# A change to a kernel

A Trainium2 kernel in raw Bass. Each change is traced through the code before it is run; then its result is given, and at the end why.

## The inputs

The reference program's inputs, by name, type and shape:

~~~text
x: float32 [16, 128, 256]
ctx_1024: float32 [16, 128, 256]
g_xattn: float32 [1]
g_ffn: float32 [1]
L0_ffn_router_w: float32 [256, 8]
L0_ffn_w1: float32 [8, 256, 1024]
L0_ffn_b1: float32 [8, 1024]
L0_ffn_w2: float32 [8, 1024, 256]
L0_ffn_b2: float32 [8, 256]
~~~

## The kernel

This version passes the check below. Parts that the changes do not touch are left out, as marked.

~~~python
import math
from contextlib import ExitStack
import numpy as np
import concourse.bass as bass
from concourse import mybir
ALU = mybir.AluOpType
ACT = mybir.ActivationFunctionType
AX = mybir.AxisListType
F32 = mybir.dt.float32
BF16 = mybir.dt.bfloat16
I32 = mybir.dt.int32
U32 = mybir.dt.uint32
P = 128
B, S, D = 16, 128, 256
HEADS, HD = 16, 16
E, H, TOPK = 8, 1024, 2
TOKENS = B * S
DC = D // P
HC = H // P
UNITS = TOKENS * TOPK // P + E - 1
PAIRS = (UNITS - E) // 2
SINGLES = max(E, UNITS - 2 * PAIRS)
TILES = PAIRS + SINGLES
UNITS_RUN = 2 * PAIRS + SINGLES
TCOLS = UNITS_RUN + UNITS_RUN % 2
ROWS = 2 * P
EPS = 1e-5
SLOTS = 4
HOT = 4
HOTS = TOPK * B // HOT
SPARE = P
CQ, SQ, CK, SK = 0, D, 2 * D, 3 * D
IDENT = 4 * D
CAUSAL = IDENT + P
IOTA = CAUSAL + P
# ... lines 36 to 38 left out
NCONST = BELOW8 + E
IDENT_B, BEFORE_B, ONES_B, NCONST_B = 0, P, 2 * P, 3 * P
# ... lines 41 to 67 left out
def swapped(ap):
    return ap.rearrange("p (a b) -> p a b", b=2)[:, :, ::-1]
def pairs(ap):
    return ap.rearrange("p (a b) -> p a b", b=2)
def build(nc, x, ctx, gates, router_w, w1, b1, w2, b2, const, const_b, out):
    with ExitStack() as stack:
        def sb(name, shape, dt):
            return stack.enter_context(nc.sbuf_tensor(name, shape, dt))
        def psum(name, shape, dt=F32):
            return stack.enter_context(nc.psum_tensor(name, shape, dt))
        def sem(name):
            return stack.enter_context(nc.semaphore(name))
        def sem2(name):
            return [sem(f"{name}{par}") for par in range(2)]
# ... lines 82 to 85 left out
        normed_dram = nc.dram_tensor("normed_rows", [TOKENS, 2 * D], BF16, kind="Internal").ap()
        cst = sb("cst", [P, NCONST], F32)
        cstb = sb("cstb", [P, NCONST_B], BF16)
        gate = sb("gate", [P, 2], F32)
# ... lines 90 to 93 left out
        w1s = sb("w1s", [P, E * 2 * DC * H], BF16)
        w2s = sb("w2s", [P, E * 2 * HC * D], BF16)
        raw = sb("raw", [P, 4 * H], F32)
        raw1 = [raw[:, par * H:(par + 1) * H] for par in range(2)]
# ... lines 98 to 102 left out
        xin = [seq_in[:, s * D:(s + 1) * D] for s in range(SLOTS)]
# ... lines 104 to 106 left out
        mean1, mean2 = moments[:, 0, :], moments[:, 1, :]
        veps = sb("veps", [P, 2], F32)
        rstd = sb("rstd", [P, 2], F32)
        rotary = sb("rotary", [P, 5 * D], F32)
        xn, turn, kturn, qrot, krot = (rotary[:, n * D:(n + 1) * D] for n in range(5))
        ksplit = sb("ksplit", [P, HEADS, 4, HD], BF16)
# ... lines 113 to 116 left out
        smask = [masked[:, 4 * j * P:4 * (j + 1) * P].rearrange("p (g n) -> p g n", g=4) for j in range(4)]
        halves = masked[:, 0:NCONST_B]
        stats2 = sb("stats2", [P, 6], F32)
        x2n = sb("x2n", [P, D], F32)
        x2split = [sb(f"x2split{s}", [P, 2 * D], BF16) for s in range(SLOTS)]
        x2T = sb("x2T", [P, DC, P], F32)
        outT = sb("outT", [P, 4 * P], F32)
        logits = sb("logits", [P, B * E], F32)
        others = sb("others", [P, B * E], F32)
        ties = sb("ties", [P, B * E], F32)
# ... lines 127 to 167 left out
        rows_in = [seq_in[:, 2 * p * D:2 * (p + 1) * D].bitcast(BF16).rearrange("p (h d) -> p h d", h=2)
                   for p in range(2)]
        rowsT = [rotary[:, 2 * p * D:2 * (p + 1) * D].bitcast(BF16).rearrange("p (s c n) -> p s c n", s=2, c=DC)
                 for p in range(2)]
        gelu_even = sb("gelu_even", [P, 2, HC, ROWS], BF16)
# ... lines 173 to 184 left out
        bank = [psum(f"bank{n}", [P, 512]) for n in range(8)]
        sc_ps = bank[0:4]
        kT_ps = bank[4][:, :].bitcast(BF16)
        qT_ps = bank[5][:, :].bitcast(BF16)
        outT_ps = bank[0]
        o_ps = bank[6]
        r_ps = bank[7]
        logit_ps = r_ps[:, D:D + E]
        rank_ps = bank[0]
        table_ps = bank[1]
# ... lines 195 to 200 left out
        halves_in = sem("halves_in")
        xc_in, raw_in = [sem(f"xc_in{s}") for s in range(SLOTS)], sem2("raw_in")
        stats1_ok, mean1_ok, stats2_ok, mean2_ok = sem("stats1_ok"), sem("mean1_ok"), sem("stats2_ok"), sem("mean2_ok")
        veps_ok, rstd_ok = sem("veps_ok"), sem("rstd_ok")
        kterms, krot_ok, khi_ok, k_ok = sem("kterms"), sem("krot_ok"), sem("khi_ok"), sem("k_ok")
        xn_ok, qterms, qrot_ok, qhi_ok, q_ok = sem("xn_ok"), sem("qterms"), sem("qrot_ok"), sem("qhi_ok"), sem("q_ok")
        kT_made, qT_made, kT_ok, qT_ok = sem("kT_made"), sem("qT_made"), sem("kT_ok"), sem("qT_ok")
        score_made = sem("score_made")
        s0_ok, copied, selected = sem("s0_ok"), sem("copied"), sem("selected")
        pads_set, outT_made, outT_ok, out_made = sem("pads_set"), sem("outT_made"), sem("outT_ok"), sem("out_made")
        x1_ok = sem("x1_ok")
        x1_out, x2_out = sem2("x1_out"), sem2("x2_out")
        x2n_ok, x2hi_ok, x2lo_ok = sem("x2n_ok"), sem("x2hi_ok"), sem("x2lo_ok")
        x2T_made, x2T_ok, logit_made, logit_ok = sem("x2T_made"), sem("x2T_ok"), sem("logit_made"), sem("logit_ok")
        w1hi_ok, w1lo_ok, w2hi_ok, w2lo_ok = sem("w1hi_ok"), sem("w1lo_ok"), sem("w2hi_ok"), sem("w2lo_ok")
        route_step, chosen_ok, rank_made = sem("route_step"), sem("chosen_ok"), sem("rank_made")
        gap_ok, ratio_ok = sem("gap_ok"), sem("ratio_ok")
# ... lines 218 to 226 left out
        def over_sequences(step):
            def run(eng):
                for n in range(-2, 2):
                    step(0, n)
                with eng.Fori(0, B // SLOTS - 1) as i:
                    for n in range(2, 2 + SLOTS):
                        step(i, n)
                for n in range(B - 2, B + 2):
                    step(0, n)
            return run
        def real(i, n):
            return not isinstance(i, int) or 0 <= n < B
        def num(i, n):
            return SLOTS * i + n
        def half_num(i, n):
            return SLOTS // 2 * i + n // 2
        def w1_at(i, n):
            return half_num(i, n) * (2 * DC * H) + n % 2 * H
        def w2_at(i, n):
            return half_num(i, n) * (2 * HC * D) + n % 2 * H
        def twice(ap):
            return ap.rearrange("p (h d) -> p h d", d=HD).unsqueeze(2).to_broadcast([P, HEADS, 2, HD])
        def own(eng, sem, value):
            if not isinstance(value, int):
                value = eng.lower_val(value)
            eng.wait_ge(const_in, 48)
            eng.wait_ge(sem, value)
        def shift(tile, by):
            t, k, par, one = tile
            return t + by, k + (par + by) // 2, (par + by) % 2, (t + by >= PAIRS if isinstance(t, int) else one)
        def tile_exists(tile):
            return not isinstance(tile[0], int) or 0 <= tile[0] < TILES
        def parts(tile):
            t, k, par, one = tile
            if one:
                return [(t + PAIRS, (par + PAIRS) % 2, k + (par + PAIRS) // 2)]
            return [(2 * t, 0, t), (2 * t + 1, 1, t)]
        def units_through(tile):
            return parts(tile)[-1][0] + 1
        def units_of_parity_through(tile):
            t, k, par, one = tile
            return k + 1 + (PAIRS + 1 - par) // 2 if one else 2 * (k + 1)
        def over_tiles(eng, step, at_bounds=lambda: None):
            def peeled(first, last):
                for t in range(first, last):
                    step((t, t // 2, t % 2, t >= PAIRS))
            def looped(first, last, one):
                at_bounds()
                with eng.Fori(first // 2, last // 2) as i:
                    step((2 * i, i, 0, one))
                    step((2 * i + 1, i, 1, one))
                at_bounds()
# ... lines 279 to 287 left out
        def _(sp):
            def load_seq(i, n):
                rows = bass.ds(num(i, n) * P, P)
                sp.dma_start(xin[n % SLOTS], x_rows[rows, :]).then_inc(xc_in[n % SLOTS], 16)
                sp.dma_start(cin[n % SLOTS], ctx_rows[rows, :]).then_inc(xc_in[n % SLOTS], 16)
            def load_raw(i, n):
                sp.dma_start(raw1[n % 2], w1_rows[bass.ds(num(i, n) * P, P), :]).then_inc(raw_in[n % 2], 16)
                sp.dma_start(raw2[n % 2].rearrange("p (c d) -> p c d", c=4),
                             w2_rows[bass.ds(num(i, n) * 4 * P, 4 * P), :].rearrange("(c p) d -> p c d", p=P)
                             ).then_inc(raw_in[n % 2], 16)
            load_seq(0, 0)
            sp.dma_start(cst[:, :], const).then_inc(const_in, 16)
            sp.dma_start(halves[:, :], const_b).then_inc(halves_in, 16)
            sp.dma_start(gate[:, :], gates.to_broadcast([P, 2])).then_inc(gates_in, 16)
            sp.dma_start(rw[:, :, :], router_w.rearrange("(c p) e -> p c e", p=P)).then_inc(const_in, 16)
            sp.dma_start(b1c[:, :], b1).then_inc(const_in, 16)
# ... lines 304 to 310 left out
            def step(i, n):
                if real(i, n - 2):
                    if real(i, n + 2):
                        sp.wait_ge(x2n_ok, num(i, n - 1))
                        sp.wait_ge(x1_out[n % 2], 16 * half_num(i, n))
                        load_seq(i, n + 2)
                    sp.wait_ge(x2lo_ok, num(i, n - 1))
                    sp.dma_start(normed_dram[bass.ds(num(i, n - 2) * P, P), :],
                                 x2split[(n - 2) % SLOTS][:, :]).then_inc(x2_out[n % 2], 16)
                if real(i, n - 1):
                    sp.wait_ge(x1_ok, num(i, n))
                    sp.dma_start(out[bass.ds(num(i, n - 1) * P, P), :],
                                 xin[(n - 1) % SLOTS]).then_inc(x1_out[(n - 1) % 2], 16)
                    if real(i, n + 1):
                        if real(i, n - 2):
                            sp.wait_ge(x2_out[n % 2], 16 * half_num(i, n))
                        sp.wait_ge(w1lo_ok, num(i, n))
                        sp.wait_ge(w2lo_ok, num(i, n))
                        load_raw(i, n + 1)
            over_sequences(step)(sp)
            sp.wait_ge(hot_used, HOTS // 2)
            sp.dma_start(b2bc, b2.to_broadcast([P, E * D])).then_inc(b2_in, 16)
            sp.wait_ge(scattered[0], 16 * ((UNITS_RUN + 1) // 2))
            sp.wait_ge(scattered[1], 16 * (UNITS_RUN // 2))
        @block.gpsimd
        def _(pool):
            pool.memset(zero_rows[:, :], 0.0).then_inc(zeros_set, 1)
            pool.memset(context[:, :, D:D + HD], 0.0).then_inc(pads_set, 1)
            pool.memset(minus_half[:, :], -0.5).then_inc(half_set, 1)
            pool.wait_ge(half_set, 1)
            def inverse_roots(i, n):
                one, two = real(i, n + 2), real(i, n - 1)
                columns = slice(0 if one else 1, 2 if two else 1)
                if one:
                    own(pool, mean1_ok, num(i, n + 3))
                if two:
                    own(pool, mean2_ok, num(i, n))
                pool.tensor_scalar(veps[:, columns], moments[:, columns, 1], EPS, None, ALU.add).then_inc(veps_ok, 1)
                pool.wait_ge(veps_ok, num(i, n + 3))
                pool.tensor_tensor(rstd[:, columns], veps[:, columns], minus_half[:, columns],
                                   ALU.pow).then_inc(rstd_ok, 1)
            def select(i, n, j):
                own(pool, copied, 3 * num(i, n) + j)
                pool.affine_select(out=smask[j], in_=smask[j], compare_op=ALU.is_ge, fill=0.0, base=0,
                                   pattern=[[0, 4], [1, P]], channel_multiplier=-1).then_inc(selected, 1)
            def step(i, n):
                if real(i, n):
                    select(i, n, 1)
                    select(i, n, 2)
                if real(i, n + 2) or real(i, n - 1):
                    inverse_roots(i, n)
                if real(i, n):
                    select(i, n, 3)
                if real(i, n + 2):
                    pool.wait_ge(khi_ok, num(i, n + 3))
                    pool.tensor_tensor(ksplit[:, :, 1::2, :], twice(krot), ksplit[:, :, 0::2, :],
                                       ALU.subtract).then_inc(k_ok, 1)
                if real(i, n):
                    pool.wait_ge(w2hi_ok, num(i, n + 1))
                    at = w2_at(i, n)
                    pool.tensor_tensor(w2s[:, bass.ds(at + HC * D, H)], raw2[n % 2], w2s[:, bass.ds(at, H)],
                                       ALU.subtract).then_inc(w2lo_ok, 1)
            over_sequences(step)(pool)
            def gather(tile):
                par = tile[2]
                for half, (unit, _, _) in enumerate(parts(tile)):
                    pool.tensor_copy(gather_now[par][half][:, :],
                                     gather_row[:, bass.ds(unit, 1)]).then_inc(gather_set, 1)
                    own(pool, gather_set, unit + 1)
                    pool.indirect_dma_start(
                        out=rows_in[par][:, half, :], out_offset=None, in_=normed_dram,
                        in_offset=bass.IndirectOffsetOnAxis(ap=gather_now[par][half][:, :], axis=0),
                        bounds_check=TOKENS - 1).then_inc(gathered[par], 16)
            for c in range(HOTS):
                pool.wait_ge(tile_eq_ok, c + 1)
                pool.tensor_tensor(tile_hot[c][:, :, 1, :], tile_eq[c % 2],
                                   weight[:, c * HOT:(c + 1) * HOT].unsqueeze(2).to_broadcast([P, HOT, TCOLS]),
                                   ALU.mult).then_inc(weight_hot_ok, 1)
            pool.wait_ge(slots_ok, 2)
            for par in range(2):
                pool.wait_ge(x2_out[par], 16 * (B // 2))
                pool.wait_ge(x1_out[par], 16 * (B // 2))
            pool.wait_ge(zeros_out, 16)
            start = (0, 0, 0, False)
            gather(start)
            gather(shift(start, 1))
            pool.wait_ge(rowsT_made, 1)
            gather(shift(start, 2))
            def step_c(tile):
                if tile_exists(shift(tile, 3)):
                    pool.wait_ge(rowsT_made, tile[0] + 2)
                    gather(shift(tile, 3))
                for unit, side, k in parts(tile):
                    pool.tensor_copy(scatter_now[side][:, :],
                                     scatter_row[:, bass.ds(unit, 1)]).then_inc(scatter_set, 1)
                    own(pool, scatter_set, unit + 1)
                    pool.wait_ge(yout_ok, unit + 1)
                    own(pool, scattered[1 - side], 16 * (k + side))
                    pool.indirect_dma_start(
                        out=out, out_offset=bass.IndirectOffsetOnAxis(ap=scatter_now[side][:, :], axis=0),
                        in_=yout[side], in_offset=None, bounds_check=TOKENS + SPARE - 1,
                        compute_op=ALU.add).then_inc(scattered[side], 16)
            over_tiles(pool, step_c)
        @block.scalar
        def _(act):
            act.wait_ge(gates_in, 16)
            nc.scalar.activation(gate[:, :], gate[:, :], ACT.Tanh).then_inc(gates_ready, 1)
            act.wait_ge(halves_in, 16)
            nc.scalar.copy(cstb[:, :], halves[:, :]).then_inc(halves_ok, 1)
            def step(i, n):
                if real(i, n - 1):
                    act.wait_ge(outT_made, num(i, n))
                    if real(i, n - 2):
                        act.wait_ge(out_made, num(i, n - 1))
                    nc.scalar.copy(outT[:, :], outT_ps[:, :]).then_inc(outT_ok, 1)
                if real(i, n):
                    for j in range(1, 4):
                        act.wait_ge(score_made, 4 * num(i, n) + j)
                        nc.scalar.copy(smask[j], sc_ps[j][:, :]).then_inc(copied, 1)
                if real(i, n - 2):
                    act.wait_ge(x2T_made, num(i, n - 1))
                    nc.scalar.copy(x2T[:, :, :], r_ps[:, 0:D]).then_inc(x2T_ok, 1)
                if real(i, n + 1):
                    act.wait_ge(kT_made, num(i, n + 2))
                    nc.scalar.copy(kT[:, :, :], kT_ps[:, 0:8 * P]).then_inc(kT_ok, 1)
                    act.wait_ge(qT_made, num(i, n + 2))
                    nc.scalar.copy(qT[:, :, :], qT_ps[:, 0:8 * P]).then_inc(qT_ok, 1)
                if real(i, n):
                    act.wait_ge(raw_in[n % 2], 32 * (half_num(i, n) + 1))
                    nc.scalar.copy(w2s[:, bass.ds(w2_at(i, n), H)], raw2[n % 2]).then_inc(w2hi_ok, 1)
                if real(i, n + 2):
                    act.wait_ge(krot_ok, num(i, n + 3))
                    nc.scalar.copy(ksplit[:, :, 0::2, :], twice(krot)).then_inc(khi_ok, 1)
                if real(i, n):
                    nc.scalar.copy(w1s[:, bass.ds(w1_at(i, n), H)], raw1[n % 2]).then_inc(w1hi_ok, 1)
                if real(i, n - 1):
                    act.wait_ge(x2n_ok, num(i, n))
                    nc.scalar.copy(x2split[(n - 1) % SLOTS][:, 0:D], x2n[:, :]).then_inc(x2hi_ok, 1)
                if real(i, n + 2):
                    act.wait_ge(qrot_ok, num(i, n + 3))
                    nc.scalar.copy(qsplit[:, :, 0:2, :], twice(qrot)).then_inc(qhi_ok, 1)
            over_sequences(step)(act)
            act.wait_ge(gap_ok, 1)
            nc.scalar.activation(ratio[:, :], gap[:, :], ACT.Exp).then_inc(ratio_ok, 1)
            act.wait_ge(experts_ok, 1)
            act.wait_ge(w1lo_ok, B)
            act.wait_ge(w2lo_ok, B)
            def step_c(tile):
                t, one = tile[0], tile[3]
                n = P if one else ROWS
                e = act.value_load(tile_expert[0:1, bass.ds(t, 1)], min_val=0, max_val=E - 1)
                for pair in range(4):
                    act.wait_ge(h_made, 4 * t + pair + 1)
                    if tile_exists(shift(tile, -1)):
                        act.wait_ge(glo_ok, 4 * t + pair - 3)
                    for c in (2 * pair, 2 * pair + 1):
                        last = nc.scalar.activation(act32[:, c * ROWS:c * ROWS + n],
                                                    h_ps[pair][:, c % 2 * ROWS:c % 2 * ROWS + n],
                                                    ACT.Gelu, bias=b1c[:, bass.ds(e * HC + c, 1)])
                    last.then_inc(gelu_ok, 1)
            over_tiles(act, step_c)
        @block.vector
        def _(dve):
            dve.wait_ge(const_in, 48)
            dve.wait_ge(gates_ready, 1)
            def stats_first(i, n):
                dve.wait_ge(xc_in[n % SLOTS], 32 * (i + n // SLOTS + 1))
                nc.vector.bn_stats(stats[:, :], xin[n % SLOTS]).then_inc(stats1_ok, 1)
            def moments_first(i, n):
                own(dve, stats1_ok, num(i, n + 1))
                nc.vector.bn_aggr(mean1, stats[:, :]).then_inc(mean1_ok, 1)
            def stats_second(i, n):
                dve.wait_ge(x1_ok, num(i, n + 1))
                nc.vector.bn_stats(stats2[:, :], xin[n % SLOTS]).then_inc(stats2_ok, 1)
            def moments_second(i, n):
                own(dve, stats2_ok, num(i, n + 1))
                nc.vector.bn_aggr(mean2, stats2[:, :]).then_inc(mean2_ok, 1)
            def rotary_k_terms(i, n):
                s = n % SLOTS
                nc.vector.tensor_tensor(krot, cin[s], cst[:, CK:CK + D], ALU.mult).then_inc(kterms, 1)
                nc.vector.tensor_tensor(pairs(kturn), swapped(cin[s]), pairs(cst[:, SK:SK + D]),
                                        ALU.mult).then_inc(kterms, 1)
            def rotary_k(i, n):
                dve.wait_ge(kterms, 2 * num(i, n + 1))
                nc.vector.tensor_tensor(krot, krot, kturn, ALU.add).then_inc(krot_ok, 1)
            def prepare_q(i, n):
                s = n % SLOTS
                dve.wait_ge(rstd_ok, num(i, n + 1))
                nc.vector.tensor_scalar(xn, xin[s], mean1[:, 0:1], rstd[:, 0:1],
                                        ALU.subtract, ALU.mult).then_inc(xn_ok, 1)
                dve.wait_ge(xn_ok, num(i, n + 1))
                nc.vector.tensor_tensor(qrot, xn, cst[:, CQ:CQ + D], ALU.mult).then_inc(qterms, 1)
                nc.vector.tensor_tensor(pairs(turn), swapped(xn), pairs(cst[:, SQ:SQ + D]),
                                        ALU.mult).then_inc(qterms, 1)
                dve.wait_ge(qterms, 2 * num(i, n + 1))
                nc.vector.tensor_tensor(qrot, qrot, turn, ALU.add).then_inc(qrot_ok, 1)
            def split_q(i, n):
                dve.wait_ge(qhi_ok, num(i, n + 1))
                nc.vector.tensor_tensor(qsplit[:, :, 2:4, :], twice(qrot), qsplit[:, :, 0:2, :],
                                        ALU.subtract).then_inc(q_ok, 1)
            def step(i, n):
                last = (n - 1) % SLOTS
                if real(i, n + 2):
                    stats_first(i, n + 2)
                    if real(i, n + 1):
                        dve.wait_ge(k_ok, num(i, n + 2))
                    rotary_k_terms(i, n + 2)
                    moments_first(i, n + 2)
                    rotary_k(i, n + 2)
                if real(i, n - 1):
                    dve.wait_ge(out_made, num(i, n))
                    by_head = xin[last].rearrange("p (h d) -> p h d", d=HD)
                    nc.vector.scalar_tensor_tensor(
                        out=by_head, in0=o_ps[:, :].rearrange("p (h d) -> p h d", d=32)[:, :, 0:HD],
                        scalar=gate[:, 0:1], in1=by_head, op0=ALU.mult, op1=ALU.add).then_inc(x1_ok, 1)
                    stats_second(i, n - 1)
                if real(i, n):
                    dve.wait_ge(score_made, 4 * num(i, n) + 4)
                    nc.vector.tensor_tensor(smask[0], sc_ps[0][:, :].rearrange("p (g n) -> p g n", g=4),
                                            cst[:, CAUSAL:CAUSAL + P].unsqueeze(1).to_broadcast([P, 4, P]),
                                            ALU.mult).then_inc(s0_ok, 1)
                if real(i, n - 1):
                    moments_second(i, n - 1)
                if real(i, n - 1):
                    dve.wait_ge(w1hi_ok, num(i, n))
                    at = w1_at(i, n - 1)
                    nc.vector.tensor_tensor(w1s[:, bass.ds(at + DC * H, H)], raw1[(n - 1) % 2], w1s[:, bass.ds(at, H)],
                                            ALU.subtract).then_inc(w1lo_ok, 1)
                if real(i, n - 2):
                    dve.wait_ge(logit_made, num(i, n - 1))
                    nc.vector.tensor_copy(logits[:, bass.ds(num(i, n - 2) * E, E)],
                                          logit_ps).then_inc(logit_ok, 1)
                if real(i, n - 1):
                    dve.wait_ge(rstd_ok, num(i, n + 3))
                    if real(i, n - 2):
                        dve.wait_ge(x2T_made, num(i, n - 1))
                    nc.vector.tensor_scalar(x2n[:, :], xin[last], mean2[:, 0:1], rstd[:, 1:2],
                                            ALU.subtract, ALU.mult).then_inc(x2n_ok, 1)
                if real(i, n + 2):
                    prepare_q(i, n + 2)
                if real(i, n - 1):
                    dve.wait_ge(x2hi_ok, num(i, n))
                    nc.vector.tensor_tensor(x2split[last][:, D:2 * D], x2n[:, :], x2split[last][:, 0:D],
                                            ALU.subtract).then_inc(x2lo_ok, 1)
                if real(i, n + 2):
                    split_q(i, n + 2)
            over_sequences(step)(dve)
            steps = 0
            def then(ins):
                nonlocal steps
                steps += 1
                ins.then_inc(route_step, 1)
                dve.wait_ge(route_step, steps)
            def by_sequence(ap):
                return ap.rearrange("p (b e) -> p b e", e=E)
            def over_experts(ap):
                return ap.unsqueeze(2).to_broadcast([P, B, E])
            below8 = cst[:, BELOW8:BELOW8 + E].unsqueeze(1).to_broadcast([P, B, E])
            dve.wait_ge(logit_ok, B)
            for choice in range(TOPK):
                left = logits if choice == 0 else others
                then(nc.vector.tensor_reduce(best[:, choice, :], by_sequence(left[:, :]), AX.X, ALU.max))
                then(nc.vector.tensor_tensor(by_sequence(ties[:, :]), by_sequence(left[:, :]),
                                             over_experts(best[:, choice, :]), ALU.is_equal))
                then(nc.vector.tensor_tensor(by_sequence(ties[:, :]), by_sequence(ties[:, :]), below8, ALU.mult))
                then(nc.vector.tensor_reduce(first[:, :], by_sequence(ties[:, :]), AX.X, ALU.min))
                then(nc.vector.tensor_tensor(onehot[:, choice, :, :], below8, over_experts(first[:, :]),
                                             ALU.is_equal))
                if choice == 0:
                    then(nc.vector.scalar_tensor_tensor(
                        out=others[:, :], in0=onehot[:, 0, :, :].rearrange("p b e -> p (b e)"), scalar=-3e38,
                        in1=logits[:, :], op0=ALU.mult, op1=ALU.add))
            nc.vector.tensor_tensor(gap[:, :], best[:, 1, :], best[:, 0, :], ALU.subtract).then_inc(gap_ok, 1)
            nc.vector.memset(chosen[:, B, :], 0.0).then_inc(chosen_ok, 1)
            nc.vector.tensor_tensor(chosen[:, 0:B, :], onehot[:, 0, :, :], onehot[:, 1, :, :],
                                    ALU.add).then_inc(chosen_ok, 1)
            dve.wait_ge(ratio_ok, 1)
            then(nc.vector.tensor_scalar(total[:, :], ratio[:, :], 1.0, None, ALU.add))
            then(nc.vector.reciprocal(inverse[:, :], total[:, :]))
            then(nc.vector.tensor_scalar(weight[:, 0:B], inverse[:, :], gate[:, 1:2], None, ALU.mult))
            then(nc.vector.tensor_tensor(weight[:, B:2 * B], weight[:, 0:B], ratio[:, :], ALU.mult))
            dve.wait_ge(rank_made, 1)
            then(nc.vector.tensor_scalar(count_i[:, :], rank_ps[:, B * E:(B + 1) * E], float(P - 1), None, ALU.add))
            nc.vector.tensor_scalar(parts_i[:, 0, :], count_i[:, :], 7, None, ALU.arith_shift_right)
            then(nc.vector.tensor_scalar(parts_i[:, 1, :], count_i[:, :], 8, None, ALU.arith_shift_right))
            then(nc.vector.tensor_copy(parts_f[:, :, :], parts_i[:, :, :]))
            then(nc.vector.tensor_tensor_scan(pair_end[:, :], twos, twos, 0.0, ALU.add, ALU.bypass))
            then(nc.vector.tensor_tensor(pair_start[:, :], pair_end[:, :], twos, ALU.subtract))
            then(nc.vector.tensor_scalar(pair_end[:, :], pair_end[:, :], float(PAIRS), None, ALU.min))
            then(nc.vector.tensor_scalar(pair_start[:, :], pair_start[:, :], float(PAIRS), None, ALU.min))
            then(nc.vector.tensor_tensor(paired[:, :], pair_end[:, :], pair_start[:, :], ALU.subtract))
            nc.vector.tensor_scalar(wide_base[:, :], pair_start[:, :], float(ROWS), None, ALU.mult)
            nc.vector.tensor_scalar(wide_rows[:, :], paired[:, :], float(ROWS), None, ALU.mult)
            then(nc.vector.scalar_tensor_tensor(out=single[:, :], in0=paired[:, :], scalar=-2.0, in1=units,
                                                op0=ALU.mult, op1=ALU.add))
            then(nc.vector.tensor_tensor_scan(single_end[:, :], single[:, :], single[:, :], 0.0, ALU.add, ALU.bypass))
            then(nc.vector.tensor_tensor(single_start[:, :], single_end[:, :], single[:, :], ALU.subtract))
            then(nc.vector.tensor_scalar(jump[:, :], single_start[:, :], float(2 * PAIRS), float(P), ALU.add, ALU.mult))
            then(nc.vector.tensor_tensor(jump[:, :], jump[:, :], wide_rows[:, :], ALU.subtract))
            then(nc.vector.tensor_tensor(jump[:, :], jump[:, :], wide_base[:, :], ALU.subtract))
            def each(ap):
                return ap.unsqueeze(1).to_broadcast([P, B, E])
            rank = rank_ps[:, 0:B * E].rearrange("p (b e) -> p b e", e=E)
            then(nc.vector.tensor_tensor(beyond[:, :, :], rank, each(wide_rows[:, :]), ALU.is_ge))
            nc.vector.tensor_tensor(slot[:, :, :], rank, each(wide_base[:, :]), ALU.add)
            then(nc.vector.tensor_tensor(beyond[:, :, :], beyond[:, :, :], each(jump[:, :]), ALU.mult))
            then(nc.vector.tensor_tensor(slot[:, :, :], slot[:, :, :], beyond[:, :, :], ALU.add))
            for choice in range(TOPK):
                then(nc.vector.tensor_tensor(slot_k[:, choice, :, :], onehot[:, choice, :, :], slot[:, :, :],
                                             ALU.mult))
            then(nc.vector.tensor_reduce(slots[:, :], slot_k[:, :, :, :].rearrange("p k b e -> p (k b) e"),
                                         AX.X, ALU.add))
            then(nc.vector.tensor_copy(slots_i[:, :], slots[:, :]))
            then(nc.vector.tensor_scalar(tile_i[:, :], slots_i[:, :], 7, None, ALU.arith_shift_right))
            then(nc.vector.tensor_copy(tile_f[:, :], tile_i[:, :]))
            nc.vector.scalar_tensor_tensor(out=lane_f[:, :], in0=tile_f[:, :], scalar=-float(P),
                                           in1=slots[:, :], op0=ALU.mult, op1=ALU.add).then_inc(lanes_ok, 1)
            def onto(ap, width):
                return ap.unsqueeze(2).to_broadcast([P, HOT, width])
            for c in range(HOTS):
                columns = slice(c * HOT, (c + 1) * HOT)
                if c >= 2:
                    dve.wait_ge(weight_hot_ok, c - 1)
                nc.vector.tensor_tensor(tile_eq[c % 2],
                                        cst[:, IOTA:IOTA + TCOLS].unsqueeze(1).to_broadcast([P, HOT, TCOLS]),
                                        onto(tile_f[:, columns], TCOLS), ALU.is_equal).then_inc(tile_eq_ok, 1)
                token = TOKEN1 + c * HOT % B
                dve.wait_ge(tile_eq_ok, c + 1)
                nc.vector.tensor_tensor(tile_hot[c][:, :, 0, :], tile_eq[c % 2], onto(cst[:, token:token + HOT], TCOLS),
                                        ALU.mult).then_inc(token_hot_ok, 1)
                if c == 0:
                    dve.wait_ge(lanes_ok, 1)
                nc.vector.tensor_tensor(lane_hot[c], cst[:, IOTA:IOTA + P].unsqueeze(1).to_broadcast([P, HOT, P]),
                                        onto(lane_f[:, columns], P), ALU.is_equal).then_inc(lane_hot_ok, 1)
            def ended(first, count, ends):
                return nc.vector.tensor_tensor(
                    tile_ge[:, first:first + count, :],
                    cst[0:1, IOTA:IOTA + count].unsqueeze(2).to_broadcast([1, count, E]),
                    ends[0:1, :].unsqueeze(1).to_broadcast([1, count, E]), ALU.is_ge)
            ended(0, PAIRS, pair_end)
            then(ended(PAIRS, SINGLES, single_end))
            then(nc.vector.tensor_reduce(tile_exp[:, :], tile_ge[:, :, :], AX.X, ALU.add))
            nc.vector.tensor_scalar(tile_expert[:, :], tile_exp[:, :], float(E - 1), None,
                                    ALU.min).then_inc(experts_ok, 1)
            dve.wait_ge(hot_used, HOTS)
            then(nc.vector.tensor_copy(table[:, :, :], table_ps[:, 0:2 * TCOLS]))
            then(nc.vector.tensor_scalar(row_less1[:, :], table[:, 0, :], -1.0, None, ALU.add))
            then(nc.vector.tensor_scalar(empty[:, :], table[:, 0, :], 0.0, cst[:, SPARE1:SPARE1 + 1],
                                         ALU.is_equal, ALU.mult))
            nc.vector.tensor_scalar(gather_row[:, :], row_less1[:, :], 0.0, None, ALU.max).then_inc(slots_ok, 1)
            nc.vector.tensor_tensor(scatter_row[:, :], row_less1[:, :], empty[:, :], ALU.add).then_inc(slots_ok, 1)
            def rows_transposed(tile):
                t, k, par, one = tile
                n = P if one else ROWS
                dve.wait_ge(rowsT_made, t + 1)
                nc.vector.tensor_copy(rowsT[par].rearrange("p s c n -> p (s c) n")[:, :, 0:n],
                                      t_ps[:, 0:4 * ROWS].rearrange("p (s n) -> p s n", s=4)[:, :, 0:n]
                                      ).then_inc(rowsT_ok, 1)
# ... lines 669 to 671 left out
            def split(tile, pair):
                t, k, par, one = tile
                n = P if one else ROWS
                c = slice(2 * pair, 2 * pair + 2)
                piece = act32[:, 2 * pair * ROWS:2 * (pair + 1) * ROWS].rearrange("p (c n) -> p c n", c=2)[:, :, 0:n]
                dve.wait_ge(gelu_ok, 4 * t + pair + 1)
                nc.vector.tensor_copy(ghi[par][:, c, 0:n], piece).then_inc(ghi_ok, 1)
                dve.wait_ge(ghi_ok, 4 * t + pair + 1)
                nc.vector.tensor_tensor(glo[par][:, c, 0:n], piece, ghi[par][:, c, 0:n],
                                        ALU.subtract).then_inc(glo_ok, 1)
            def weigh(tile):
                t = tile[0]
                e = dve.value_load(tile_expert[0:1, bass.ds(t, 1)], min_val=0, max_val=E - 1)
                if tile_exists(shift(tile, -1)):
                    dve.wait_ge(yout_ok, parts(tile)[0][0])
                dve.wait_ge(y_made, t + 1)
                for unit, side, k in parts(tile):
                    nc.vector.tensor_tensor(ysum[side], y_ps[side][:, 0:D], b2bc[:, bass.ds(e * D, D)],
                                            ALU.add).then_inc(ysum_ok, 1)
                for unit, side, k in parts(tile):
                    dve.wait_ge(ysum_ok, unit + 1)
                    if not (isinstance(unit, int) and unit < 2):
                        dve.wait_ge(scattered[side], 16 * k)
                    nc.vector.tensor_scalar(yout[side], ysum[side], slot_gate[:, bass.ds(unit, 1)],
                                            None, ALU.mult).then_inc(yout_ok, 1)
            def step_c(tile):
                for pair in range(4):
                    split(tile, pair)
                    if pair == 2 and tile_exists(shift(tile, 1)):
                        rows_transposed(shift(tile, 1))
                if tile_exists(shift(tile, -1)):
                    weigh(shift(tile, -1))
# ... lines 704 to 706 left out
        def _(pe):
# ... lines 708 to 711 left out
            def transpose_kq(i, n):
                for source, to, ready, made, copied_out in ((ksplit, kT_ps, k_ok, kT_made, kT_ok),
                                                            (qsplit, qT_ps, q_ok, qT_made, qT_ok)):
                    if real(i, n - 1):
                        pe.wait_ge(copied_out, num(i, n))
                    pe.wait_ge(ready, num(i, n + 1))
                    for g in range(HEADS // 2):
                        last = nc.tensor.transpose(to[:, g * P:(g + 1) * P],
                                                   source[:, 2 * g:2 * g + 2, :, :].rearrange("p h s d -> p (h s d)"),
                                                   identity_b)
                    last.then_inc(made, 1)
            def scores(i, n, which):
# ... lines 724 to 726 left out
                for j in which:
# ... lines 728 to 733 left out
                    for g in range(4):
                        at = j // 2 * 4 + g
                        last = nc.tensor.matmul(sc_ps[j][:, g * P:(g + 1) * P], kT[rows, at, :], qT[rows, at, :],
                                                start=True, stop=True)
                    last.then_inc(score_made, 1)
            def values(i, n):
                t = num(i, n)
                pe.wait_ge(s0_ok, t + 1)
                pe.wait_ge(selected, 3 * t + 3)
                for h in range(HEADS):
                    at, column = h // 4, 32 * (h % 4)
                    last = nc.tensor.matmul(outT_ps[column:column + 32, at * P:(at + 1) * P],
                                            context[:, n % SLOTS, h * HD:h * HD + 32],
                                            smask[h // 8 * 2 + h % 2][:, h % 8 // 2, :], start=True, stop=True)
                last.then_inc(outT_made, 1)
            def transpose_outputs(i, n):
                pe.wait_ge(outT_ok, num(i, n + 1))
                if real(i, n - 1):
                    pe.wait_ge(x1_ok, num(i, n))
                for j in range(4):
                    last = nc.tensor.transpose(o_ps[:, j * P:(j + 1) * P], outT[:, j * P:(j + 1) * P],
                                               cst[:, IDENT:IDENT + P])
                last.then_inc(out_made, 1)
            def transpose_normed(i, n):
                pe.wait_ge(x2n_ok, num(i, n + 1))
                for d in range(DC):
                    last = nc.tensor.transpose(r_ps[:, d * P:(d + 1) * P], x2n[:, d * P:(d + 1) * P],
                                               cst[:, IDENT:IDENT + P])
                last.then_inc(x2T_made, 1)
            def router(i, n):
                pe.wait_ge(x2T_ok, num(i, n + 1))
                for d in range(DC):
                    last = nc.tensor.matmul(logit_ps, x2T[:, d, :], rw[:, d, :],
                                            start=(d == 0), stop=(d == DC - 1))
                last.then_inc(logit_made, 1)
            def step(i, n):
                if real(i, n):
                    scores(i, n, (1, 2, 3))
                if real(i, n - 1):
                    transpose_outputs(i, n - 1)
                if real(i, n):
                    scores(i, n, (0,))
                if real(i, n - 2):
                    transpose_normed(i, n - 2)
                if real(i, n + 1):
                    transpose_kq(i, n + 1)
                if real(i, n - 2):
                    router(i, n - 2)
                if real(i, n):
                    values(i, n)
# ... lines 784 to 802 left out
            def transpose_rows(tile):
                t, k, par, one = tile
                pe.wait_ge(gathered[par], 16 * units_of_parity_through(tile))
                if tile_exists(shift(tile, -1)):
                    pe.wait_ge(rowsT_ok, t)
                for n in range(4):
                    for half in range(len(parts(tile))):
                        at = n * ROWS + half * P
                        last = nc.tensor.transpose(t_ps[:, at:at + P], rows_in[par][:, half, n * P:(n + 1) * P],
                                                   identity_b)
                last.then_inc(rowsT_made, 1)
# ... lines 814 to 848 left out
            def key(tile):
                return tile[0] if isinstance(tile[0], int) else tile[2]
            def load_expert(tile):
                return pe.value_load(tile_expert[0:1, bass.ds(tile[0], 1)], min_val=0, max_val=E - 1)
            pe.wait_ge(experts_ok, 1)
            pe.wait_ge(w1lo_ok, B)
            pe.wait_ge(w2lo_ok, B)
            start = (0, 0, 0, False)
# ... lines 857 to 859 left out
            def step_c(tile):
                if tile_exists(shift(tile, 1)):
                    hidden(shift(tile, 1))
                if tile_exists(shift(tile, 2)):
                    transpose_rows(shift(tile, 2))
                output(tile)
            over_tiles(pe, step_c, at_bounds=known.clear)
def kernel(x, ctx_1024, g_xattn, g_ffn, L0_ffn_router_w, L0_ffn_w1, L0_ffn_b1, L0_ffn_w2, L0_ffn_b2):
# ... lines 868 to 883 left out
    args = [nc.dram_tensor(n, a.shape, mybir.dt.from_np(a.dtype), kind="ExternalInput").ap() for n, a in arrays.items()]
    out = nc.dram_tensor("out_rows", [TOKENS + SPARE, D], F32, kind="ExternalOutput").ap()
# ... lines 886 to 889 left out
~~~

## The check

Each version is built for the chip and then run in the instruction-level simulator with its race detector on. The run must end, and the outputs must be finite and agree with the reference within bounds. A version can fail by a data race, a semaphore race, a deadlock, NaN or inf, wrong values, a read of memory that it has not written, or a refusal by the build. The simulator fills memory that was never written with NaN and refuses most reads of bytes that still belong to an earlier tile.

## Change 1, to the kernel above

~~~diff
--- before.py
+++ after.py
@@ -361,11 +361,6 @@
                     inverse_roots(i, n)
                 if real(i, n):
                     select(i, n, 3)
-                if real(i, n + 2):
-                    pool.wait_ge(khi_ok, num(i, n + 3))
-                    pool.tensor_tensor(ksplit[:, :, 1::2, :], twice(krot), ksplit[:, :, 0::2, :],
-                                       ALU.subtract).then_inc(k_ok, 1)
-                if real(i, n):
                     pool.wait_ge(w2hi_ok, num(i, n + 1))
                     at = w2_at(i, n)
                     pool.tensor_tensor(w2s[:, bass.ds(at + HC * D, H)], raw2[n % 2], w2s[:, bass.ds(at, H)],
@@ -487,73 +482,91 @@
                 nc.vector.bn_aggr(mean2, stats2[:, :]).then_inc(mean2_ok, 1)
             def rotary_k_terms(i, n):
                 s = n % SLOTS
+                if real(i, n - 1):
+                    dve.wait_ge(k_ok, num(i, n))
                 nc.vector.tensor_tensor(krot, cin[s], cst[:, CK:CK + D], ALU.mult).then_inc(kterms, 1)
                 nc.vector.tensor_tensor(pairs(kturn), swapped(cin[s]), pairs(cst[:, SK:SK + D]),
                                         ALU.mult).then_inc(kterms, 1)
             def rotary_k(i, n):
                 dve.wait_ge(kterms, 2 * num(i, n + 1))
                 nc.vector.tensor_tensor(krot, krot, kturn, ALU.add).then_inc(krot_ok, 1)
-            def prepare_q(i, n):
-                s = n % SLOTS
+            def normalise_first(i, n):
                 dve.wait_ge(rstd_ok, num(i, n + 1))
-                nc.vector.tensor_scalar(xn, xin[s], mean1[:, 0:1], rstd[:, 0:1],
+                nc.vector.tensor_scalar(xn, xin[n % SLOTS], mean1[:, 0:1], rstd[:, 0:1],
                                         ALU.subtract, ALU.mult).then_inc(xn_ok, 1)
+            def rotary_q_terms(i, n):
                 dve.wait_ge(xn_ok, num(i, n + 1))
                 nc.vector.tensor_tensor(qrot, xn, cst[:, CQ:CQ + D], ALU.mult).then_inc(qterms, 1)
                 nc.vector.tensor_tensor(pairs(turn), swapped(xn), pairs(cst[:, SQ:SQ + D]),
                                         ALU.mult).then_inc(qterms, 1)
+            def rotary_q(i, n):
                 dve.wait_ge(qterms, 2 * num(i, n + 1))
                 nc.vector.tensor_tensor(qrot, qrot, turn, ALU.add).then_inc(qrot_ok, 1)
-            def split_q(i, n):
+            def low_k(i, n):
+                dve.wait_ge(khi_ok, num(i, n + 1))
+                nc.vector.tensor_tensor(ksplit[:, :, 1::2, :], twice(krot), ksplit[:, :, 0::2, :],
+                                        ALU.subtract).then_inc(k_ok, 1)
+            def low_q(i, n):
                 dve.wait_ge(qhi_ok, num(i, n + 1))
                 nc.vector.tensor_tensor(qsplit[:, :, 2:4, :], twice(qrot), qsplit[:, :, 0:2, :],
                                         ALU.subtract).then_inc(q_ok, 1)
+            def first_residual(i, n):
+                dve.wait_ge(out_made, num(i, n + 1))
+                by_head = xin[n % SLOTS].rearrange("p (h d) -> p h d", d=HD)
+                nc.vector.scalar_tensor_tensor(
+                    out=by_head, in0=o_ps[:, :].rearrange("p (h d) -> p h d", d=32)[:, :, 0:HD],
+                    scalar=gate[:, 0:1], in1=by_head, op0=ALU.mult, op1=ALU.add).then_inc(x1_ok, 1)
+            def mask_bank_0(i, n):
+                dve.wait_ge(score_made, 4 * num(i, n) + 4)
+                nc.vector.tensor_tensor(smask[0], sc_ps[0][:, :].rearrange("p (g n) -> p g n", g=4),
+                                        cst[:, CAUSAL:CAUSAL + P].unsqueeze(1).to_broadcast([P, 4, P]),
+                                        ALU.mult).then_inc(s0_ok, 1)
+            def split_w1(i, n):
+                dve.wait_ge(w1hi_ok, num(i, n + 1))
+                at = w1_at(i, n)
+                nc.vector.tensor_tensor(w1s[:, bass.ds(at + DC * H, H)], raw1[n % 2], w1s[:, bass.ds(at, H)],
+                                        ALU.subtract).then_inc(w1lo_ok, 1)
+            def keep_logits(i, n):
+                dve.wait_ge(logit_made, num(i, n + 1))
+                nc.vector.tensor_copy(logits[:, bass.ds(num(i, n) * E, E)], logit_ps).then_inc(logit_ok, 1)
+            def normalise_second(i, n):
+                dve.wait_ge(rstd_ok, num(i, n + 4))
+                if real(i, n - 1):
+                    dve.wait_ge(x2T_made, num(i, n))
+                nc.vector.tensor_scalar(x2n[:, :], xin[n % SLOTS], mean2[:, 0:1], rstd[:, 1:2],
+                                        ALU.subtract, ALU.mult).then_inc(x2n_ok, 1)
+            def low_second(i, n):
+                dve.wait_ge(x2hi_ok, num(i, n + 1))
+                nc.vector.tensor_tensor(x2split[n % SLOTS][:, D:2 * D], x2n[:, :], x2split[n % SLOTS][:, 0:D],
+                                        ALU.subtract).then_inc(x2lo_ok, 1)
             def step(i, n):
-                last = (n - 1) % SLOTS
+                if real(i, n - 1):
+                    first_residual(i, n - 1)
+                    stats_second(i, n - 1)
+                if real(i, n):
+                    mask_bank_0(i, n)
                 if real(i, n + 2):
                     stats_first(i, n + 2)
-                    if real(i, n + 1):
-                        dve.wait_ge(k_ok, num(i, n + 2))
                     rotary_k_terms(i, n + 2)
+                if real(i, n - 1):
+                    moments_second(i, n - 1)
+                if real(i, n + 2):
                     moments_first(i, n + 2)
                     rotary_k(i, n + 2)
-                if real(i, n - 1):
-                    dve.wait_ge(out_made, num(i, n))
-                    by_head = xin[last].rearrange("p (h d) -> p h d", d=HD)
-                    nc.vector.scalar_tensor_tensor(
-                        out=by_head, in0=o_ps[:, :].rearrange("p (h d) -> p h d", d=32)[:, :, 0:HD],
-                        scalar=gate[:, 0:1], in1=by_head, op0=ALU.mult, op1=ALU.add).then_inc(x1_ok, 1)
-                    stats_second(i, n - 1)
+                if real(i, n - 2):
+                    keep_logits(i, n - 2)
+                if real(i, n - 1):
+                    normalise_second(i, n - 1)
+                if real(i, n + 2):
+                    normalise_first(i, n + 2)
+                    rotary_q_terms(i, n + 2)
+                    rotary_q(i, n + 2)
                 if real(i, n):
-                    dve.wait_ge(score_made, 4 * num(i, n) + 4)
-                    nc.vector.tensor_tensor(smask[0], sc_ps[0][:, :].rearrange("p (g n) -> p g n", g=4),
-                                            cst[:, CAUSAL:CAUSAL + P].unsqueeze(1).to_broadcast([P, 4, P]),
-                                            ALU.mult).then_inc(s0_ok, 1)
-                if real(i, n - 1):
-                    moments_second(i, n - 1)
-                if real(i, n - 1):
-                    dve.wait_ge(w1hi_ok, num(i, n))
-                    at = w1_at(i, n - 1)
-                    nc.vector.tensor_tensor(w1s[:, bass.ds(at + DC * H, H)], raw1[(n - 1) % 2], w1s[:, bass.ds(at, H)],
-                                            ALU.subtract).then_inc(w1lo_ok, 1)
-                if real(i, n - 2):
-                    dve.wait_ge(logit_made, num(i, n - 1))
-                    nc.vector.tensor_copy(logits[:, bass.ds(num(i, n - 2) * E, E)],
-                                          logit_ps).then_inc(logit_ok, 1)
-                if real(i, n - 1):
-                    dve.wait_ge(rstd_ok, num(i, n + 3))
-                    if real(i, n - 2):
-                        dve.wait_ge(x2T_made, num(i, n - 1))
-                    nc.vector.tensor_scalar(x2n[:, :], xin[last], mean2[:, 0:1], rstd[:, 1:2],
-                                            ALU.subtract, ALU.mult).then_inc(x2n_ok, 1)
+                    split_w1(i, n)
+                if real(i, n - 1):
+                    low_second(i, n - 1)
                 if real(i, n + 2):
-                    prepare_q(i, n + 2)
-                if real(i, n - 1):
-                    dve.wait_ge(x2hi_ok, num(i, n))
-                    nc.vector.tensor_tensor(x2split[last][:, D:2 * D], x2n[:, :], x2split[last][:, 0:D],
-                                            ALU.subtract).then_inc(x2lo_ok, 1)
-                if real(i, n + 2):
-                    split_q(i, n + 2)
+                    low_q(i, n + 2)
             over_sequences(step)(dve)
             steps = 0
             def then(ins):
~~~

### Trace

1. Hunk by hunk.
   - Hunk 1, Pool `step`: removes `pool.wait_ge(khi_ok, num(i, n + 3))` and the `tensor_tensor` that writes `ksplit[:, :, 1::2, :]` from `krot` with `.then_inc(k_ok, 1)`. The w2 low part (`w2s`, `raw2`, `w2hi_ok`, `w2lo_ok`) now sits under the `real(i, n)` of `select(i, n, 3)`.
   - Hunk 2, Vector helpers: `rotary_k_terms` gains `dve.wait_ge(k_ok, num(i, n))`. `prepare_q` becomes `normalise_first`, `rotary_q_terms` and `rotary_q` (`xn`, `qrot`, `turn`). `split_q` becomes `low_q`.
   - Hunk 2, new definition: `low_k` (`khi_ok`, `krot`, `ksplit`, `k_ok`).
   - Hunk 2, bodies moved into functions: `first_residual` (`o_ps`, bank 6, `x1_ok`), `mask_bank_0` (`smask[0]`, bank 0), `split_w1`, `keep_logits` (bank 7), `normalise_second` (`x2n`), `low_second` (`x2split`).
   - Hunk 2, Vector `step`: a new call order. `split_w1` is called for n instead of n - 1.

2. The w2 part on Pool. Before, its guard was `real(i, n)`; now it follows `select(i, n, 3)` under the same guard. At n = 0 it waits `w2hi_ok >= 1`, at n = 2 with i = 1 it waits `num + 1 = 7`, and at n = 15 it waits 16. Counts and guard are unchanged, so this move closes.

3. Helper indices. `first_residual(i, n - 1)` waits `out_made` at `num(i, n)`, as before. `normalise_second(i, n - 1)` waits `rstd_ok` at `num(i, n + 3)`, as before, and `x2T_made` at `num(i, n - 1)` when `real(i, n - 2)`. `low_second(i, n - 1)` waits `x2hi_ok` at `num(i, n)`. `keep_logits(i, n - 2)` waits `logit_made` at `num(i, n - 1)`. All match the removed text.

4. `split_w1(i, n)` waits `w1hi_ok >= num(i, n + 1)`. ACT does the w1 copy for n in its own step n, before its `x2hi` and `qhi` copies, so the count arrives in the same step. The total of `w1lo_ok` is still 16, one per sequence, as `act.wait_ge(w1lo_ok, B)` needs. Sync's wait `w1lo_ok >= num(i, n)` before reloading `raw1` is met earlier than before. Does the earlier place close a cycle? At step n the ACT copy follows `kT_made`/`qT_made` for n + 1 and `krot_ok` for n + 2. Vector issues `rotary_k(i, n + 2)` before `split_w1`, and the q inputs for n + 1 come from the previous step. The call itself adds no cycle.

5. Who produces `k_ok`? Removed from Pool: `pool.tensor_tensor(ksplit[:, :, 1::2, :], ... ).then_inc(k_ok, 1)`. Added: `low_k`, whose body holds the only remaining printed `.then_inc(k_ok, 1)`. The question is where `low_k` is called.

6. The new Vector `step`, call by call: `first_residual`, `stats_second`, `mask_bank_0`, `stats_first`, `rotary_k_terms`, `moments_second`, `moments_first`, `rotary_k`, `keep_logits`, `normalise_second`, `normalise_first`, `rotary_q_terms`, `rotary_q`, `split_w1`, `low_second`, `low_q`. The last block is `if real(i, n + 2): low_q(i, n + 2)`. `low_k` is not among them, and no helper calls it. A Python `def` that is never called issues no instruction. So the odd quarters of `ksplit` are never written and `k_ok` stays at 0.

7. Who waits for `k_ok`? On the PE, `transpose_kq` takes `ready = k_ok` for `ksplit` and does `pe.wait_ge(ready, num(i, n + 1))`. On Vector, `rotary_k_terms` does `dve.wait_ge(k_ok, num(i, n))` once `real(i, n - 1)` holds. The semaphore is in use on both engines and both thresholds are at least 1.

8. First trip, n = -2, i = 0, Vector: `real(0, 0)` is true, the guards for n = -2 and n - 1 = -3 are false.
   - `stats_first(0, 0)` waits `xc_in[0] >= 32`, met by the two loads of `load_seq(0, 0)`.
   - `rotary_k_terms(0, 0)` skips the `k_ok` wait, as `real(0, -1)` is false. It gives `kterms` = 2.
   - `moments_first` gives `mean1_ok` = 1, and `rotary_k` waits `kterms >= 2` and gives `krot_ok` = 1.
   - Pool's `inverse_roots` waits `mean1_ok >= 1` and `veps_ok >= 1`, and gives `rstd_ok` = 1.
   - `normalise_first`, `rotary_q_terms` and `rotary_q` wait 1, 1 and 2, and `qrot_ok` becomes 1.
   - ACT: `krot_ok >= 1`, `khi_ok` = 1; then `qrot_ok >= 1`, `qhi_ok` = 1. `low_q` gives `q_ok` = 1.
   The step completes with `k_ok` = 0.

9. Is there a race in that first step, which would come earlier? `krot` is written by `rotary_k_terms`, rewritten after the `kterms` wait, and read by ACT after `krot_ok`. `xn` is read after `xn_ok`, and `qrot` is rewritten after `qterms >= 2`. `rstd` column 0 is read after `rstd_ok >= 1`. The `qsplit` low half is written after `qhi_ok`. Each pair crosses a semaphore, so nothing here is met before the stop.

10. Second trip, n = -1. Vector: `stats_first(0, 1)` waits `xc_in[1] >= 32` and overwrites `stats`. The `bn_aggr` of sequence 0 had finished, since `rstd_ok >= 1` was seen after Pool saw `mean1_ok >= 1`. Then `rotary_k_terms(0, 1)`: `real(0, 0)` is true, so `dve.wait_ge(k_ok, 1)`. With no increment issued anywhere in the printed program, this wait never ends.

11. The other engines at n = -1. PE: `real(0, 0)` leads to `transpose_kq(0, 0)`, which waits `k_ok >= 1` before the first K transpose and stops, so `kT_made` stays 0. ACT: `real(0, 0)` leads to `act.wait_ge(kT_made, 1)` and stops. Pool: `inverse_roots(0, -1)` waits `mean1_ok >= 2`, which needs `moments_first(0, 1)`, behind the stopped Vector wait. Sync stops at `x1_ok >= 1` in step n = 1, where its `real(i, n - 1)` first holds. Every engine with remaining work is blocked.

12. Could the unwritten part of `ksplit` be read first? The only printed reader is `transpose_kq`, and its read stands behind `k_ok >= 1`, so no NaN is read. The Trainium skill's hang page names an unsatisfiable set of dependencies or semaphore waits as a kernel-level cause of hangs; this is that case.

13. Left-out lines: `scores` and the PE prologue are partly missing. The diff does not touch them. The printed waits count exactly one `k_ok` per sequence, which the removed Pool instruction supplied by itself, so an unseen extra increment would have broken the earlier counts.

14. Weighing. The moved w2 and w1 splits and the renamed helpers keep their counts. The certain fault, met on every schedule, is the missing producer of `k_ok`: PE and Vector both stop in step n = -1 waiting for 1 with the semaphore at 0. The order of the later steps is never reached. The forecast is a deadlock.

Verdict before the run: it deadlocks (chance of passing: 2 in 100).

### Result

The version deadlocked.

~~~text
DeadlockException: Deadlock detected!
simulate(): machine quiescent with 53 timeline(s) still parked — deadlock:
  core 0 I-1045: parked on SemWait { wait: SyncWait { sync_type: semaphore, id: 130, ant_name: Some("kT_made"), wait_mode: sem_ge_imm, wait_value: Some(1), wait_reg: None }, receive_overhead_ns: 8 }
  core 0 I-2474: parked on SemWait { wait: SyncWait { sync_type: semaphore, id: 124, ant_name: Some("k_ok"), wait_mode: sem_ge_imm, wait_value: Some(1), wait_reg: None }, receive_overhead_ns: 7 }
[cut]
~~~

## Trying a fix

Steps 6, 10 and 11 found this: `low_k` is never called, so the message parks I-2474 on `k_ok` and I-1045 on `kT_made`, each for 1. The message is cut. One call after `rotary_q` supplies the producer where `khi_ok` is due, before ACT's w1 copy.

~~~diff
--- before.py
+++ after.py
@@ -562,4 +562,5 @@
                     rotary_q_terms(i, n + 2)
                     rotary_q(i, n + 2)
+                    low_k(i, n + 2)
                 if real(i, n):
                     split_w1(i, n)
~~~

Each sequence again adds one to `k_ok`, and the next `rotary_k_terms` finds its count. ACT gives `khi_ok` after `krot_ok` and the previous `kT_made`, so rewriting `ksplit` is ordered behind the PE's reads and no wait circle appears. The remaining risk is the reordered Vector step, never reached before, against the left-out waits in `scores`. The printed counts agree, so a pass is likely. Chance of passing: 88 in 100.

The patched version passed the check.

The pass confirms that one `low_k` call supplies `k_ok` and that the reordered Vector step runs to its end under the check; the patched version was not run on a chip. The patch cures the fault and gives up no part of the change. The forecast's "never reached before" is too wide: the trip at n = -2 had completed. Its doubt about `scores` rested on left-out lines. No hunk was tested alone.

## Why change 1 failed

The rule comes from the code: a semaphore wait for more than the count so far needs an increment that is really issued, and a Python function that is not called issues none. Before the change, Pool's block in its `step` wrote the odd quarters of `ksplit` and added one to `k_ok` for each sequence, which met the waits for `k_ok` on PE and Vector.

A chip would be harmed: the Trainium skill's page on debugging hangs lists unsatisfiable semaphore waits as a cause of hangs.

The trace in hindsight. Step 6 decided it by listing the sixteen calls of the new `step`; steps 10 and 11, which put the waits at value 1, hold as well. Step 13 rested on left-out lines: its inference that a further increment "would have broken the earlier counts" is a guess, but the parked `k_ok` wait settles that none arrived. The finding in step 4 that the earlier `split_w1(i, n)` adds no cycle is borne out in the simulator by the patched version, which keeps that call. The order of the later steps, which step 14 left open, passed there too.

To carry over. When a change moves an instruction with its semaphore increment into a helper, on the same engine or another, look for the call of that helper, and count the increments left against every wait on that semaphore.
